# Window and global softmax attention over image tokens with depthwise convolution

A Trainium2 kernel in Tile, and a series of changes to it. Each change is traced through the code, then its result is given.

Each image passes through eight horizontal window units, eight vertical window units and two global units, with projections, a depthwise convolution and output products issued between them. TensorE writes score tiles into the single `all_scores` PSUM tile, ScalarE takes exponentials into three "pt" slots, and TensorE then forms weighted values and row sums, which VectorE normalises. Per-image work other than scores, exponentials and weighted values is a `Task` in a lane of `Flow`: `step` issues one scores group and one held values group, then fills the engines with waiting tasks by due date. `require` forces a task and its dependencies out where a unit needs them. Tile supplies the semaphores and slots, and `needs` and `after` order the issue of slot readers ahead of refills.

## The inputs

The reference program's inputs, by name, type and shape:

~~~text
x: float32 [8, 64, 64, 256]
L0_conv_w_qkv: float32 [256, 512]
L0_conv_b_qkv: float32 [512]
L0_conv_dw_kernel: float32 [3, 3, 256, 1]
L0_conv_dw_bias: float32 [256]
L0_conv_w_out: float32 [256, 256]
L0_conv_b_out: float32 [256]
L1_conv_wf: float32 [256, 32]
L1_conv_bf: float32 [32]
L1_conv_uf: float32 [1, 32]
L1_conv_wg: float32 [256, 32]
L1_conv_bg: float32 [32]
L1_conv_ug: float32 [1, 32]
L1_conv_wh: float32 [256, 32]
L1_conv_bh: float32 [32]
L1_conv_uh: float32 [1, 32]
L1_conv_wv: float32 [32, 256]
L1_conv_bv: float32 [256]
L1_conv_uv: float32 [1, 256]
L1_conv_gamma: float32 [1]
~~~

## The kernel

This version passes the check below. Parts that the changes do not touch are left out, as marked.

~~~python
from collections import defaultdict, deque
from contextlib import ExitStack
from functools import cache, partial
from types import SimpleNamespace
import concourse.bass as bass
import concourse.tile as tile
from concourse import mybir
from concourse._compat import with_exitstack
from concourse.masks import make_identity
F32 = mybir.dt.float32
I32 = mybir.dt.int32
AF = mybir.ActivationFunctionType
ALU = mybir.AluOpType
AX = mybir.AxisListType
P = 128
C = 256
H = W = 64
N = H * W
TB = 512
NB = N // TB
D = 32
NQ = P // D
L2_EPS = 1e-12
SUM_MAX, SUM_MIN = 1e20, 1e-20
def quad(r):
    return slice(r * D, (r + 1) * D)
HALVES = 2
QH = 5
HV = (3, 6)
SCORES, VALUES, PROD, TURN, DRAIN = 0.96, 0.88, 0.86, 0.65, 0.11
EXP, EVICT, COPY, VIEW = 1.8, 0.62, 0.52, 0.42
ADD, NORM, SWISH, TAP, CONTEXT = 2.36, 2.5, 1.15, 0.77, 1.85
PE_LAG, LAG = 0.28, 0.1
SHUFFLE, LOAD, HALO = 8.0, 4.5, 2.6
class Task:
    def __init__(self, pieces, due=0, needs=(), after=(), ready=0, bank=False):
        self.pieces, self.due, self.ready = deque(pieces), due, ready
        self.needs, self.after, self.bank = list(needs), list(after), bank
        self.done, self.end, self.first = False, 0.0, None
    def begin(self):
        return max((n.end for n in self.needs), default=0.0)
    def work(self, engine):
        return sum(d for _, chain in self.pieces for e, d in chain if e == engine)
class Flow:
    def __init__(self):
        self.t = 0
        self.clock = dict(pe=0.0, act=0.0, dve=0.0)
        self.lanes = dict(pe=[], turn=[], act=[], dve=[], sp=[])
        self.open = None
        self.held = None
        self.exp_end = 0.0
    def add(self, lane, *args, **kw):
        task = Task(*args, **kw)
        task.lane = lane
        self.lanes[lane].append(task)
        return task
    def run(self, task):
        fn, chain = task.pieces.popleft()
        fn()
        now = task.begin()
        if task.lane == "sp":
            now = max(now, self.clock["pe"])
        for engine, took in chain:
            if engine in self.clock:
                now = max(now, self.clock[engine])
                self.clock[engine] = now + took
            now += took + (PE_LAG if engine == "pe" else LAG)
        task.end = now
        if task.bank:
            self.open = task if task.pieces else None
        if not task.pieces:
            task.done = True
            self.lanes[task.lane].remove(task)
    def require(self, *tasks):
        for task in tasks:
            while not task.done:
                self.require(*task.needs, *task.after)
                self.run(task)
    def waiting(self, lane):
        return [
            k
            for k in self.lanes[lane]
            if self.t >= k.ready
            and all(n.done for n in k.needs)
            and all(n.done for n in k.after)
            and (not k.bank or self.open in (None, k))
        ]
    def fill_pe(self, late):
        limit = self.exp_end + LAG - DRAIN
        begun = self.clock["pe"]
        while True:
            now = self.clock["pe"]
            tasks = [k for k in self.waiting("pe") if k.begin() <= now + 0.1]
            if not tasks:
                return
            total, rate = 0.0, 0.0
            for k in sorted(tasks, key=lambda k: k.due):
                total += k.work("pe")
                rate = max(rate, total / max(1, k.due - self.t))
            goal = max(limit, min(begun, now) + rate) if now == begun else goal
            for k in sorted(tasks, key=lambda k: (k is not self.open, k.due)):
                chain = dict(k.pieces[0][1])
                if k.due > self.t and "act" in chain:
                    evicted = max(self.clock["act"], now + chain["pe"] + PE_LAG) + chain["act"]
                    if evicted > late:
                        continue
                if now + chain["pe"] / 2 > goal and k.due > self.t:
                    continue
                self.run(k)
                break
            else:
                return
    def fill_act(self, late):
        while True:
            now = self.clock["act"]
            tasks = [
                k for k in self.waiting("act")
                if k.due <= self.t or max(now, k.begin()) + k.pieces[0][1][0][1] <= late
            ]
            if not tasks:
                return
            self.run(min(tasks, key=lambda k: k.due))
    def fill_dve(self):
        until = self.clock["pe"]
        while self.clock["dve"] < until:
            now = self.clock["dve"]
            tasks = self.waiting("dve")
            ready = [k for k in tasks if k.begin() <= now + 0.05]
            if ready:
                self.run(min(ready, key=lambda k: k.due))
                continue
            soon = min(tasks, key=lambda k: k.begin(), default=None)
            if soon is None or soon.begin() >= until:
                return
            self.run(soon)
    def step(self, scores, values):
        c = self.clock
        if scores:
            scores()
            c["pe"] = max(c["pe"] + DRAIN, self.exp_end + LAG) + SCORES
            c["act"] = max(c["act"], c["pe"] + PE_LAG) + EXP
            before, self.exp_end = self.exp_end, c["act"]
        else:
            before = self.exp_end
            c["pe"] = self.exp_end = max(c.values()) + 3.0
        for task in sorted(self.waiting("turn"), key=lambda k: k.due):
            if task.begin() <= c["pe"] + 0.1:
                self.run(task)
        if self.held:
            self.held()
            c["pe"] = max(c["pe"] + DRAIN, before + LAG) + VALUES
        self.held = values
        late = self.exp_end + LAG + DRAIN + SCORES + PE_LAG
        self.fill_act(late - 0.7)
        self.fill_pe(late)
        self.fill_act(late)
        self.fill_dve()
        for task in self.waiting("sp"):
            if task.due <= self.t:
                self.run(task)
        self.t += 1
    def drain(self):
        while any(self.lanes.values()) or self.held:
            self.step(None, None)
def part_of(n, terms):
    w = TB // HALVES
    return n % terms, slice(n // terms * w, (n // terms + 1) * w)
def product(nc, out, lhsT, rhs, start=True, stop=True):
    for r in range(lhsT.shape[1] // D):
        nc.tensor.matmul(out[quad(r), :], lhsT=lhsT[:, quad(r)], rhs=rhs, start=start, stop=stop)
@with_exitstack
def tile_attention_blocks(
# ... lines 173 to 189 left out
):
    nc = tc.nc
    B = xT.shape[0]
    PSUM = bass.MemoryType.PSUM
    const = ctx.enter_context(tc.tile_pool(name="const", bufs=1))
    ps_mm = ctx.enter_context(tc.tile_pool(name="ps_mm", bufs=2, space=PSUM))
    def mm_tile(name):
        return ps_mm.tile([P, TB], F32, tag="mm", name=name)
    ident = const.tile([P, P], F32, name="ident")
    make_identity(nc, ident)
    ones = const.tile([P, P], F32, name="ones")
    nc.gpsimd.memset(ones, 1.0)
    wqkv_sb = const.tile([P, 2, 2 * C], F32, name="wqkv_sb")
    nc.sync.dma_start(out=wqkv_sb, in_=w_qkv.rearrange("(k p) m -> p k m", p=P))
    bqkv_sb = const.tile([P, 4], F32, name="bqkv_sb")
    nc.sync.dma_start(out=bqkv_sb, in_=b_qkv)
    dw_sb = const.tile([P, 2, 9], F32, name="dw_sb")
    nc.scalar.dma_start(out=dw_sb, in_=dw)
    nc.vector.tensor_scalar_mul(dw_sb, dw_sb, 1.0 / 6.0)
    dwb_sb = const.tile([P, 2], F32, name="dwb_sb")
    nc.scalar.dma_start(out=dwb_sb, in_=dw_bias)
    wout_sb = const.tile([P, 2, C], F32, name="wout_sb")
    nc.scalar.dma_start(out=wout_sb, in_=w_out.rearrange("(k p) m -> p k m", p=P))
    nc.vector.tensor_scalar_mul(wout_sb, wout_sb, 1.0 / 6.0)
    wcomb = const.tile([P, 2, 3 * D], F32, name="wcomb")
    bcomb = const.tile([P, 2], F32, name="bcomb")
    wv_sb = const.tile([P, NQ, C], F32, name="wv_sb")
    nc.gpsimd.memset(wv_sb, 0.0)
    bias_o = const.tile([P, 2], F32, name="bias_o")
    def second_layer_weights():
        prep_ctx = ExitStack()
        prep = prep_ctx.enter_context(tc.tile_pool(name="prep", bufs=2))
        def rows(ap, n, name):
            t = prep.tile([P, n], F32, name=name, bufs=1)
            nc.scalar.dma_start(out=t, in_=ap.to_broadcast([P, n]))
            return t
# ... lines 226 to 228 left out
        raw = prep.tile([P, 2, 3, D], F32, name="raw", bufs=1)
# ... lines 230 to 233 left out
        bout_c = prep.tile([P, 2], F32, name="bout_c", bufs=1)
        nc.scalar.dma_start(out=bout_c, in_=b_out)
        bv_c = prep.tile([P, 2], F32, name="bv_c", bufs=1)
        nc.scalar.dma_start(out=bv_c, in_=bv)
        b_raw = prep.tile([P, 2], F32, name="b_raw", bufs=1)
        nc.scalar.dma_start(out=b_raw, in_=bfgh)
        wv_raw = prep.tile([P, C], F32, name="wv_raw", bufs=1)
        for r in range(NQ):
            nc.scalar.dma_start(out=wv_raw[quad(r), :], in_=wv)
        def rsqrt_of(total, name):
            t = prep.tile([P, 1], F32, tag="sn_t", name=f"{name}_t")
            nc.vector.tensor_scalar_max(t, total, L2_EPS)
            nc.scalar.activation(t, t, AF.Sqrt)
            r = prep.tile([P, 1], F32, tag="sn_r", name=f"{name}_r")
            nc.vector.reciprocal(r, t)
            return r
        def inv_sigma(name, w3, u_r, kp):
            kc, n = len(w3), w3[0].shape[1]
            prod = prep.tile([P, C], F32, tag="sn_p", name=f"{name}_p")
# ... lines 253 to 255 left out
            a = prep.tile([P, 2], F32, tag="sn_a", name=f"{name}_a")
            nc.vector.tensor_reduce(a[:kp, :kc], pv, AX.X, ALU.add)
            a2 = prep.tile([P, 2], F32, tag="sn_a2", name=f"{name}_a2")
# ... lines 259 to 263 left out
            ss = prep.tile([P, 1], F32, tag="sn_s", name=f"{name}_s")
            nc.vector.tensor_reduce(ss, pa[:, :kc], AX.X, ALU.add)
            ra = rsqrt_of(ss, f"{name}_a")
            va = prep.tile([P, 2], F32, tag="sn_v", name=f"{name}_v")
            nc.vector.tensor_scalar_mul(va[:kp, :kc], a[:kp, :kc], ra[:kp])
            vb = prep.tile([P, 2, P], F32, tag="sn_vb", name=f"{name}_vb")
# ... lines 270 to 276 left out
            bs = prep.tile([P, C], F32, tag="sn_b", name=f"{name}_b")
# ... lines 278 to 283 left out
            sg = prep.tile([P, 1], F32, tag="sn_g", name=f"{name}_g")
            nc.vector.tensor_reduce(sg, prod[:, :n], AX.X, ALU.add)
            inv = prep.tile([P, 1], F32, tag="sn_i", name=f"{name}_i")
# ... lines 287 to 292 left out
        woutT = prep.tile([P, 2, C], F32, name="woutT", bufs=1)
# ... lines 294 to 332 left out
    seen = [const.tile([P, 2 * NB + 2, TB // D], F32, name=f"seen{i}") for i in range(2)]
    for t in seen:
        nc.gpsimd.memset(t, 1.0)
    def attention(images, load_x, out_rows, exact):
# ... lines 337 to 339 left out
        state = pools.enter_context(tc.tile_pool(name=f"state{sfx}", bufs=1))
        xpool = pools.enter_context(tc.tile_pool(name=f"xpool{sfx}", bufs=2))
        work = pools.enter_context(tc.tile_pool(name=f"work{sfx}", bufs=2))
        dram = pools.enter_context(
            tc.tile_pool(name=f"dram{sfx}", bufs=2, space=bass.MemoryType.DRAM)
        )
        ptp = pools.enter_context(tc.tile_pool(name=f"ptp{sfx}", bufs=3))
        ps_sc = pools.enter_context(tc.tile_pool(name=f"ps_sc{sfx}", bufs=1, space=PSUM))
        ps_av = pools.enter_context(tc.tile_pool(name=f"ps_av{sfx}", bufs=1, space=PSUM))
        qv = state.tile([P, NB, TB], F32, name="qv")
        kv = state.tile([P, NB, TB], F32, name="kv")
        act = [state.tile([P, 2, TB], F32, name=f"act{i}") for i in range(NB)]
        f4 = state.tile([P, N], F32, name="f4")
        gq = state.tile([P, 2, TB], F32, name="gq")
        h_sb = state.tile([P, N // P, D], F32, name="h_sb")
        all_scores = ps_sc.tile([P, NQ, TB], F32, name="s_all")
        def sc_tile(name):
            return all_scores
        def weights_of(sc, name, scale):
            pt = ptp.tile([P, NQ, TB], F32, tag="pt", name=name)
            nc.scalar.activation(pt, sc, AF.Exp, scale=scale)
            return pt
        def reciprocals(pz, rt, name):
            zt = work.tile([P, TB], F32, tag="zt", name=f"zt_{name}", bufs=1)
            nc.vector.transpose(zt, pz)
            z = zt.rearrange("p (b j) -> p b j", j=D)[:, :, 0]
            nc.vector.reciprocal(rt, z)
            rr = work.tile([P, TB], F32, tag="rr", name=f"rr_{name}", bufs=1)
            nc.vector.transpose(
                rr.rearrange("p (b j) -> p b j", j=D),
                rt.unsqueeze(2).to_broadcast([P, TB // D, D]),
            )
            return rr
        def negated_rows(negm, name):
            pm = mm_tile(f"pm_{name}")
            for r in range(NQ):
                for c in range(4):
                    nc.tensor.matmul(
                        pm[r * D : r * D + 1, c * P : (c + 1) * P],
                        lhsT=negm[:, c, r : r + 1],
                        rhs=ident,
                        start=True,
                        stop=True,
                    )
            nm = work.tile([P, TB], F32, tag="nm", name=f"nm_{name}", bufs=1)
            for r in range(NQ):
                row = slice(r * D, r * D + 1)
                nc.vector.tensor_copy(nm[row, :], pm[row, :])
            return nm
        def image(b):
            hv, qh, kh, kn, xt, vs, part = {}, {}, {}, {}, {}, {}, {}
            @cache
            def recs():
                return work.tile(
                    [P, 2 * NB + 2, TB // D], F32, tag="recs", name=f"recs_{b}", bufs=out_bufs
                )
            def note():
                for t, op in zip(seen, (ALU.max, ALU.min)):
                    nc.vector.tensor_tensor(t, t, recs(), op)
            def load(i):
                xt[i] = xpool.tile([P, 2, TB], F32, tag="x", name=f"x_{b}_{i}")
                nc.sync.dma_start(out=xt[i], in_=load_x(b, i))
            def project(i, m, n):
# ... lines 403 to 410 left out
                if n < 2 * HALVES - 1:
                    return
                bias = bqkv_sb[:, m : m + 1]
                if m == 0:
                    qh[i] = work.tile([P, TB], F32, tag="qh", name=f"qh_{b}_{i}", bufs=QH)
                    nc.scalar.activation(qh[i], pq, AF.Identity, bias=bias)
                elif m == 1:
                    for wq in range(2):
                        nc.scalar.activation(
                            qv.rearrange("p n (j i q) -> p n j i q", j=4, q=2)[
                                :, :, :, i * 8 : (i + 1) * 8, wq
                            ],
                            pq.rearrange("p (i n q j) -> p n j i q", i=8, n=NB, q=2)[
                                :, :, :, :, wq
                            ],
                            AF.Identity,
                            bias=bias,
                        )
                elif m == 2:
                    kh[i] = work.tile([P, TB], F32, tag="kh", name=f"kh_{b}_{i}", bufs=QH)
                    nc.scalar.activation(kh[i], pq, AF.Identity, bias=bias)
                else:
                    kn[i] = work.tile([P, TB], F32, tag="kn", name=f"kn_{b}_{i}", bufs=1)
                    nc.scalar.activation(kn[i], pq, AF.Identity, bias=bias)
                    nc.scalar.activation(
                        kv.rearrange("p n (r i w) -> p n r i w", r=NB, w=8)[:, :, i],
                        pq.rearrange("p (i n w) -> p n i w", i=8, n=NB),
                        AF.Identity,
                        bias=bias,
                    )
            def swish(i, half):
                k = (kn if half else kh)[i]
                t = work.tile([P, TB], F32, tag="relu", name=f"kt_{b}_{i}_{half}")
                nc.vector.tensor_scalar(t, k, 3.0, -3.0, ALU.min, ALU.max)
                v = state.tile(
                    [P, 10, W + 2], F32, tag=f"hv{half}", name=f"hv_{b}_{i}_{half}",
                    bufs=HV[half],
                )
# ... lines 449 to 460 left out
                if i:
                    before = hv[i - 1, half]
                    nc.gpsimd.tensor_copy(before[:, 9, 1 : W + 1], v[:, 1, 1 : W + 1])
                    nc.gpsimd.tensor_copy(v[:, 0, 1 : W + 1], before[:, 8, 1 : W + 1])
            def conv(i, half, taps):
                o = act[i][:, half, :].rearrange("p (r w) -> p r w", w=W)
                for tap in taps:
                    src = hv[i, half][:, tap // 3 : tap // 3 + 8, tap % 3 : tap % 3 + W]
                    wt = dw_sb[:, half, tap : tap + 1]
                    if tap == 0:
                        nc.scalar.activation(
                            o, src, AF.Identity, bias=dwb_sb[:, half : half + 1], scale=wt
                        )
                    else:
                        nc.vector.scalar_tensor_tensor(o, src, wt, o, ALU.mult, ALU.add)
            def sources(kind, i):
                return (qv[:, i, :], kv[:, i, :]) if kind else (qh[i], kh[i])
            def values(kind, i):
                k = sources(kind, i)[1]
                pt = mm_tile(f"pv_{b}_{kind}_{i}")
                for c in range(4):
                    cols = slice(c * P, (c + 1) * P)
                    product(nc, pt[:, cols], k[:, cols], ident)
                vs[kind, i] = work.tile([P, 4, P], F32, tag="vs", name=f"vs_{b}_{kind}_{i}")
                nc.scalar.copy(vs[kind, i], pt.rearrange("p (c d) -> p c d", c=4))
            def window_unit(kind, i):
                nm = f"{b}_{'hv'[kind]}{i}"
                u = {}
                def maxima():
                    q, k = sources(kind, i)
                    negm = work.tile([P, 4, NQ], F32, tag="negm", name=f"negm_{nm}")
                    for c in range(4):
                        sc = sc_tile(f"sm_{nm}_{c}")
                        for r in range(NQ):
                            nc.tensor.matmul(
                                sc[:, r, :], lhsT=q[quad(r), c * P : (c + 1) * P],
                                rhs=k[quad(r), :], start=True, stop=True,
                            )
                        nc.vector.tensor_reduce(negm[:, c, :], sc, AX.X, ALU.max, negate=True)
                    u["nm"] = negated_rows(negm, nm)
                def scores(c):
                    q, k = sources(kind, i)
                    if exact and c == 0:
                        maxima()
                    sc = sc_tile(f"s_{nm}_{c}")
                    for r in range(NQ):
                        nc.tensor.matmul(
                            sc[:, r, :], lhsT=k[quad(r), c * P : (c + 1) * P],
                            rhs=q[quad(r), :], start=True, stop=not exact,
                        )
                        if exact:
                            row = slice(r * D, r * D + 1)
                            nc.tensor.matmul(
                                sc[:, r, :], lhsT=ones[row, :], rhs=u["nm"][row, :],
                                start=False, stop=True,
                            )
                    u[c] = weights_of(sc, f"p_{nm}_{c}", D**-0.5)
                def weighted(c):
                    if c == 0:
                        u["num"] = ps_av.tile([P, TB], F32, tag="num", name=f"num_{nm}")
                    for r in range(NQ):
                        nc.tensor.matmul(
                            u["num"][quad(r), :], lhsT=vs[kind, i][:, c, quad(r)],
                            rhs=u[c][:, r, :], start=(c == 0), stop=(c == 3),
                        )
                def add():
                    u["acc"] = work.tile([P, NQ, TB], F32, tag="acc", name=f"acc_{nm}", bufs=1)
                    nc.vector.tensor_add(u["acc"], u.pop(0), u.pop(1))
                def sums(z):
                    if z == "acc":
                        u["sum"] = ps_av.tile([P, TB], F32, tag="sum", name=f"sum_{nm}")
                    pt = u.pop(z)
                    for r in range(NQ):
                        nc.tensor.matmul(
                            u["sum"][quad(r), :], lhsT=ones[:, :D], rhs=pt[:, r, :],
                            start=(z == "acc"), stop=(z == 3),
                        )
                def release():
                    u["num_sb"] = work.tile(
                        [P, TB], F32, tag="nums" if kind else "ctxh", name=f"nums_{nm}"
                    )
                    nc.scalar.copy(u["num_sb"], u["num"])
                def norm():
# ... lines 544 to 547 left out
                    if kind:
                        u["ctx"] = work.tile([P, NQ, P], F32, tag="shuf", name=f"shuf_{nm}")
                        via = dram.tile([P, NQ, P], F32, tag="via", name=f"via_{nm}")
# ... lines 551 to 556 left out
                def context():
                    a = act[i][:, kind, :]
                    if kind:
                        av = a.rearrange("p (s h m) -> p h s m", s=8, h=4)
                        ctx = u["ctx"].rearrange("p h (s m) -> p h s m", s=8)
                    else:
                        av, ctx = a, u["ctx"]
                    nc.vector.tensor_tensor(av, ctx, av, ALU.add)
                    r = work.tile([P, TB], F32, tag="relu", name=f"ct_{nm}")
                    nc.vector.tensor_scalar(r, a, 3.0, 0.0, ALU.add, ALU.max)
                    nc.vector.scalar_tensor_tensor(a, r, 6.0, a, ALU.min, ALU.mult)
# ... lines 568 to 571 left out
            def fgh_tile(name):
                return work.tile([P, TB], F32, tag="fgh", name=f"{name}_{b}")
# ... lines 574 to 609 left out
            def turn_h(z):
                ph = mm_tile(f"ph_{b}_{z}")
                for c in range(4):
                    cols = slice(c * P, (c + 1) * P)
                    nc.tensor.transpose(ph[:, cols], part["ht", z][:, cols], ident)
                nc.vector.tensor_copy(
                    h_sb[:, z * 16 : (z + 1) * 16, :].rearrange("p (r c) d -> p c r d", c=4),
                    ph.rearrange("p (c r d) -> p c r d", c=4, d=D),
                )
            def global_unit(z):
                nm = f"{b}_l{z}"
                u = {}
                def maxima():
                    m = work.tile([P, 4, NQ, NB], F32, tag="max", name=f"max_{nm}", bufs=1)
                    for c in range(4):
                        for i in range(NB):
                            sc = sc_tile(f"sm_{nm}_{c}_{i}")
                            for r in range(NQ):
                                nc.tensor.matmul(
                                    sc[:, r, :],
                                    lhsT=gq[quad(r), z, c * P : (c + 1) * P],
                                    rhs=f4[quad(r), i * TB : (i + 1) * TB],
                                    start=True, stop=True,
                                )
                            nc.vector.tensor_reduce(m[:, c, :, i], sc, AX.X, ALU.max)
                    negm = work.tile([P, 4, NQ], F32, tag="negm", name=f"negm_{nm}")
                    nc.vector.tensor_reduce(negm, m, AX.X, ALU.max, negate=True)
                    u["nm"] = negated_rows(negm, nm)
                def scores(c):
                    if exact and c == 0:
                        maxima()
                    sc = sc_tile(f"s_{nm}_{c}")
                    for r in range(NQ):
                        nc.tensor.matmul(
                            sc[:, r, :], lhsT=f4[quad(r), c * P : (c + 1) * P],
                            rhs=gq[quad(r), z, :], start=True, stop=not exact,
                        )
                        if exact:
                            row = slice(r * D, r * D + 1)
                            nc.tensor.matmul(
                                sc[:, r, :], lhsT=ones[row, :], rhs=u["nm"][row, :],
                                start=False, stop=True,
                            )
                    u[c] = weights_of(sc, f"p_{nm}_{c}", 1.0)
                def weighted(c):
                    if c == 0:
                        u["num"] = ps_av.tile([P, TB], F32, tag="num", name=f"num_{nm}")
                    for r in range(NQ):
                        nc.tensor.matmul(
                            u["num"][quad(r), :], lhsT=h_sb[:, c, :], rhs=u[c][:, r, :],
                            start=(c == 0), stop=(c == 4 * NB - 1),
                        )
                def add(c):
                    if c == 1:
                        u["acc"] = work.tile([P, NQ, TB], F32, tag="acc", name=f"acc_{nm}", bufs=1)
                        nc.vector.tensor_add(u["acc"], u.pop(0), u.pop(1))
                    else:
                        nc.vector.tensor_add(u["acc"], u["acc"], u.pop(c))
                def release():
                    u["num_sb"] = work.tile([P, TB], F32, tag="nums", name=f"nums_{nm}")
                    nc.scalar.copy(u["num_sb"], u["num"])
                def sums():
                    u["sum"] = ps_av.tile([P, TB], F32, tag="sum", name=f"sum_{nm}")
                    for r in range(NQ):
                        nc.tensor.matmul(
                            u["sum"][quad(r), :], lhsT=ones[:, :D], rhs=u["acc"][:, r, :],
                            start=True, stop=True,
                        )
                def norm():
                    rr = reciprocals(u["sum"], recs()[:, 2 * NB + z, :], nm)
                    nc.vector.tensor_mul(u["num_sb"], u["num_sb"], rr)
                    if z and not exact:
                        note()
                def result(r, m, n):
# ... lines 684 to 697 left out
                    if n == 3 * HALVES - 1:
                        ot = work.tile([P, TB], F32, tag="ot", name=f"ot_{nm}_{r}_{m}", bufs=out_bufs)
# ... lines 700 to 714 left out
        def place(u, kind):
            nonlocal t
            u.t, u.kind = t, kind
            units.append(u)
            t += u.steps
# ... lines 720 to 735 left out
        def in_turn(tag, task):
            task.after += last_users[tag][-1:]
        def weights_ready(t):
            task = Task([])
            task.done, task.step = True, t
            weights[t] = task
            return task
# ... lines 743 to 789 left out
        queues = defaultdict(list)
        def two_behind(tag, first, *last):
            queue = queues[tag]
            if len(queue) > 1:
                first.after += queue[-2]
            queue.append(last)
        loads = []
        def load(im, i, *tasks):
            task = flow.add("sp", [(partial(im.load, i), [("dma", LOAD)])], 0)
            if len(loads) > 1:
                task.after += loads[-2]
            loads.append(tasks)
            for k in tasks:
                k.needs.append(task)
        def product_pieces(f, n, *end):
            pieces = [(partial(f, k), [("pe", PROD / HALVES)]) for k in range(n * HALVES)]
            pieces[-1] = (pieces[-1][0], [("pe", PROD / HALVES), *end])
            return pieces
        for n, im in enumerate(ims):
            last = ims[n - 1] if n else None
            h, v, l = im.h, im.v, im.l
            near, far, sw, cv, pv = {}, {}, {}, {}, {}
            im.near, im.far = near, far
            for i in range(NB):
                u = h[i]
                after = [near[i - 1, 0], near[i - 1, 2]] if i else []
                after += [sw[i - QH, 0], pv[0, i - QH]] if i >= QH else []
                ready = max(0, (last.l[0].t if last else u.t) - 4)
                for m in (0, 2):
                    near[i, m] = flow.add(
                        "pe", product_pieces(partial(im.project, i, m), 2, ("act", EVICT)),
                        u.t - 1, [], after, ready, True,
                    )
                pv[0, i] = flow.add(
                    "pe", [(partial(im.values, 0, i), [("pe", PROD), ("act", COPY)])], u.t,
                    [near[i, 2]], [], max(0, u.t - 3), True,
                )
                for m in (1, 3):
                    after = [sw[i - 1, 1]] if m == 3 and i else []
                    ready, due = (last.l[0].t, last.l[0].t + 5 * i + 9 + 12 * (i >= HV[1])) if last else (0, u.t + 1)
                    end = (("act", 2 * (VIEW if m == 1 else EVICT)),)
                    far[i, m] = flow.add(
                        "pe", product_pieces(partial(im.project, i, m), 2, *end), due,
                        [], after, ready, True,
                    )
                for half in range(2):
                    due = u.t + 2 if not half else (last.l[0].t + 5 * i + 10 + 12 * (i >= HV[1])) if last else u.t + 6
                    sw[i, half] = flow.add(
                        "dve", [(partial(im.swish, i, half), [("dve", SWISH), ("dma", HALO)])],
                        due, [far[i, 3] if half else near[i, 2]],
                        [sw[k, half] for k in (i - 1,) if i]
                        + ([cv[i - HV[half], half]] if i >= HV[half] else []),
                    )
                    for k in [i - 1] * (i > 0) + [i] * (i == NB - 1):
                        due = (h[k].t if not half else v[k].t) + 8
                        tap = flow.add(
                            "act", [(partial(im.conv, k, half, (0,)), [("act", EVICT)])],
                            due - 5, [sw[k, half], sw[i, half]],
                            last.results[k] if last else [],
                        )
                        taps = [
                            (partial(im.conv, k, half, (q,)), [("dve", TAP)]) for q in range(1, 9)
                        ]
                        cv[k, half] = flow.add("dve", taps, due, [tap])
            for i in range(NB):
                pv[1, i] = flow.add(
                    "pe", [(partial(im.values, 1, i), [("pe", PROD), ("act", COPY)])], v[i].t,
                    [far[k, 3] for k in range(NB)], [], v[i].t - 3, True,
                )
# ... lines 859 to 867 left out
            for kind, k in (("f", 0), ("f", 1), ("h", 0), ("f", 2), ("f", 3), ("h", 1)):
# ... lines 869 to 877 left out
                else:
                    due = l[0].t + 16 * k - 1
                    ph[k] = flow.add(
                        "pe", product_pieces(partial(im.project_h, k), 2, ("act", EVICT)),
                        due, [context[z, i] for z in range(2) for i in range(4 * k, 4 * k + 4)],
                        after, 0, True,
                    )
                    order.append(ph[k])
                    turned[k] = flow.add(
                        "turn", [(partial(im.turn_h, k), [("pe", TURN), ("dve", TAP)])], due + 1, [ph[k]]
                    )
            for z, u in enumerate(l):
                for r in range(NQ):
                    im.results[z * NQ + r] = [
                        flow.add(
                            "pe", product_pieces(partial(u.result, r, m), 3, ("act", EVICT)),
                            u.t + u.steps + (12 + 4 * r if z else 6 + 6 * r) + 2 * m, [u.normed], [], 0, True,
                        )
                        for m in range(2)
                    ]
            for i in range(NB):
                h[i].ahead = {0: [near[i, 0], near[i, 2]]}
                v[i].ahead = {0: [*far.values()]}
                h[i].values, v[i].values = [pv[0, i]], [pv[1, i]]
                h[i].used, v[i].used = [context[0, i]], [v[i].normed]
                v[i].shuffled = [context[1, i]]
            l[0].ahead = {0: [pf[0], pf[1], turned[0]], 16: [pf[2], turned[1]], 24: [pf[3]]}
            l[1].ahead = {}
            for z, u in enumerate(l):
                u.values = []
                u.used = [k for r in range(NQ) for k in im.results[z * NQ + r]]
            if exact:
                l[0].ahead = {0: [*order, *turned.values()]}
        for k, u in enumerate(units):
            if u.kind:
                two_behind("ctxh" if u.kind == "h" else "nums", u.released, *u.used)
            if u.kind == "v":
                two_behind("shuf", u.normed, *u.shuffled)
        for n, im in enumerate(ims):
            for i in range(QH if n else 0, NB):
                more = [] if n else [im.far[i, 1], im.far[i, 3]]
                load(im, i, im.near[i, 0], im.near[i, 2], *more)
            if n + 1 < len(ims):
                nxt = ims[n + 1]
                load(nxt, 0, nxt.near[0, 0], nxt.near[0, 2])
                for i in range(NB):
                    load(nxt, i, nxt.far[i, 1], nxt.far[i, 3])
                    if i < QH - 1:
                        load(nxt, i + 1, nxt.near[i + 1, 0], nxt.near[i + 1, 2])
        def unit_scores(u, c):
            if u.kind:
                flow.require(*u.ahead.get(c, ()), *readers.pop(u.t + c - 3, ()))
            u.scores(c)
            if u.kind:
                weights[u.t + c].end = max(
                    flow.clock["act"], max(flow.clock["pe"], flow.exp_end) + SCORES + PE_LAG
                ) + EXP + LAG
        def unit_values(u, c, last):
            if c == 0 and u.kind:
                flow.require(*u.values, *([last.released] if last and last.kind else []))
            u.weighted(c)
        with tc.manual_schedule():
            last = None
            for u in units:
                for c in range(u.steps):
                    flow.step(partial(unit_scores, u, c), partial(unit_values, u, c, last))
                last = u
            flow.drain()
        pools.close()
    xv = xT.rearrange("b (k p) n -> b p k n", p=P)
# ... lines 948 to 954 left out
    check = ctx.enter_context(tc.tile_pool(name="check", bufs=1))
    lim = check.tile([P, 2], F32, name="lim")
# ... lines 957 to 962 left out
    total = check.tile([1, 1], F32, name="total")
    nc.vector.tensor_reduce(total, good[0:1, 0:2], AX.X, ALU.add)
    flag = check.tile([1, 1], I32, name="flag")
# ... lines 966 to 977 left out
def kernel(**inputs):
# ... lines 979 to 982 left out
    B = a["x"].shape[0]
    def columns(v, n):
        return v.reshape(n, P).T
# ... lines 986 to 1000 left out
        "uv": a["uv"],
        "gamma": a["gamma"].reshape(1, 1),
    }
    nc = bacc.Bacc("TRN2", target_bir_lowering=False, num_devices=1, dynamic_dma_scratch_size=1024)
    arrays, args = {}, []
    for name, v in laid.items():
        v = np.ascontiguousarray(v)
        arrays[f"in_{name}"] = v
        args.append(
            nc.dram_tensor(f"in_{name}", v.shape, mybir.dt.from_np(v.dtype), kind="ExternalInput").ap()
        )
    args.append(nc.dram_tensor("out_0", (B * C, N), F32, kind="ExternalOutput").ap())
# ... lines 1013 to 1015 left out
    out = np.asarray(r.results[0]["out_0"]).reshape(B, C, N)
    return np.ascontiguousarray(out.transpose(0, 2, 1)).reshape(B, H, W, C)
~~~

## The check

Each version is built for the chip and then run in the instruction-level simulator with its race detector on. The run must end, and the outputs must be finite and agree with the reference within bounds. A version can fail by a data race (a PSUM bank conflict among them), a semaphore race, a deadlock, NaN or inf, wrong values, a read of memory that it has not written, or a refusal by the build. The simulator fills memory that was never written with NaN and refuses most reads of bytes that still belong to an earlier tile. Tile gives a tile its slot at its first write; tiles of one tag take their slots in the order in which the code first writes them, while other ready work may be reordered; a deadlock over slots is found when the kernel is built.

## Change 1, to the kernel above

~~~diff
--- before.py
+++ after.py
@@ -812,9 +812,8 @@
             im.near, im.far = near, far
             for i in range(NB):
                 u = h[i]
-                after = [near[i - 1, 0], near[i - 1, 2]] if i else []
-                after += [sw[i - QH, 0], pv[0, i - QH]] if i >= QH else []
-                ready = max(0, (last.l[0].t if last else u.t) - 4)
+                after = [sw[i - 2, 0], pv[0, i - 2]] if i > 1 else []
+                ready = h[i - 1].t if i else max(0, u.t - 4)
                 for m in (0, 2):
                     near[i, m] = flow.add(
                         "pe", product_pieces(partial(im.project, i, m), 2, ("act", EVICT)),
~~~

The change makes each `near` task wait for `sw[i - 2, 0]` and `pv[0, i - 2]` from i = 2 on, and become ready at `h[i - 1].t` from i = 1 on. Two things are to be checked: whether all readers of a `qh` or `kh` slot are issued before the `near` task that refills it, and whether `xt[i]` still names a live "x" tile when `near[i, 0]` and `near[i, 2]` run, given the load order.

`qh` and `kh` keep `QH` = 5 slots, so index i refills the slot of i - 5. The scores of `h[i - 5]` read both tiles; `pv[0, i - 5]` and `sw[i - 5, 0]` also read `kh`. `fill_pe` opens `near[i, m]` only from `h[i - 1].t`, and `unit_scores` requires it at `h[i]`. By then the four score steps of `h[i - 5]` are issued, and `pv[0, i - 5]` was required one step after the first. `sw[i - 2, 0]` leads back through `sw[k, half] for k in (i - 1,)` to `sw[i - 5, 0]`. The next image's index 0 refills index 3: `load(nxt, 0, ...)` waits for `near[6, 0]` and `near[6, 2]`, themselves opened from `h[5].t`. Its indices 1 to 4 open only from `h` units of their own image, which follow the last image's; `near[7, m]` has brought out `sw[5, 0]`, and the "ctxh" queue of `two_behind` brings out `sw[6, 0]` and `sw[7, 0]` through the contexts.

"x" has two slots. Each load waits for all tasks of the load two before it, so the loads form two chains with one unfinished load each. At any load at most one other "x" tile has readers to come. A `far` load that replaces `xt[i]` brings the same `load_x(b, i)`, and `near[i, m]`, reading it later, keeps its slot held.

Verdict: it passes the check.

Result: the version passed the check.

## Change 2, to the kernel above

This one passes the check and is taken as given; a later change starts from it.

~~~diff
--- before.py
+++ after.py
@@ -833,12 +833,11 @@
                         [], after, ready, True,
                     )
                 for half in range(2):
-                    due = u.t + 2 if not half else (last.l[0].t + 5 * i + 10 + 12 * (i >= HV[1])) if last else u.t + 6
+                    due = u.t + 2 if not half else (last.l[0].t + 8 * i + 10) if last else u.t + 6
                     sw[i, half] = flow.add(
                         "dve", [(partial(im.swish, i, half), [("dve", SWISH), ("dma", HALO)])],
                         due, [far[i, 3] if half else near[i, 2]],
-                        [sw[k, half] for k in (i - 1,) if i]
-                        + ([cv[i - HV[half], half]] if i >= HV[half] else []),
+                        [cv[i - HV[half], half]] if i >= HV[half] else [],
                     )
                     for k in [i - 1] * (i > 0) + [i] * (i == NB - 1):
                         due = (h[k].t if not half else v[k].t) + 8
~~~

## Change 3, on top of change 2

~~~diff
--- before.py
+++ after.py
@@ -25,8 +25,7 @@
 def quad(r):
     return slice(r * D, (r + 1) * D)
 HALVES = 2
-QH = 5
-HV = (3, 6)
+HV = (3, 5)
 SCORES, VALUES, PROD, TURN, DRAIN = 0.96, 0.88, 0.86, 0.65, 0.11
 EXP, EVICT, COPY, VIEW = 1.8, 0.62, 0.52, 0.42
 ADD, NORM, SWISH, TAP, CONTEXT = 2.36, 2.5, 1.15, 0.77, 1.85
@@ -58,8 +57,6 @@
         fn, chain = task.pieces.popleft()
         fn()
         now = task.begin()
-        if task.lane == "sp":
-            now = max(now, self.clock["pe"])
         for engine, took in chain:
             if engine in self.clock:
                 now = max(now, self.clock[engine])
@@ -391,7 +388,7 @@
             @cache
             def recs():
                 return work.tile(
-                    [P, 2 * NB + 2, TB // D], F32, tag="recs", name=f"recs_{b}", bufs=out_bufs
+                    [P, 2 * NB + 2, TB // D], F32, tag="recs", name=f"recs_{b}", bufs=1
                 )
             def note():
                 for t, op in zip(seen, (ALU.max, ALU.min)):
@@ -412,7 +409,7 @@
                     return
                 bias = bqkv_sb[:, m : m + 1]
                 if m == 0:
-                    qh[i] = work.tile([P, TB], F32, tag="qh", name=f"qh_{b}_{i}", bufs=QH)
+                    qh[i] = work.tile([P, TB], F32, tag="qh", name=f"qh_{b}_{i}")
                     nc.scalar.activation(qh[i], pq, AF.Identity, bias=bias)
                 elif m == 1:
                     for wq in range(2):
@@ -427,7 +424,7 @@
                             bias=bias,
                         )
                 elif m == 2:
-                    kh[i] = work.tile([P, TB], F32, tag="kh", name=f"kh_{b}_{i}", bufs=QH)
+                    kh[i] = work.tile([P, TB], F32, tag="kh", name=f"kh_{b}_{i}")
                     nc.scalar.activation(kh[i], pq, AF.Identity, bias=bias)
                 else:
                     kn[i] = work.tile([P, TB], F32, tag="kn", name=f"kn_{b}_{i}", bufs=1)
@@ -812,9 +809,8 @@
             im.near, im.far = near, far
             for i in range(NB):
                 u = h[i]
-                after = [near[i - 1, 0], near[i - 1, 2]] if i else []
-                after += [sw[i - QH, 0], pv[0, i - QH]] if i >= QH else []
-                ready = max(0, (last.l[0].t if last else u.t) - 4)
+                after = [sw[i - 2, 0], pv[0, i - 2]] if i > 1 else []
+                ready = h[i - 1].t if i else max(0, u.t - 4)
                 for m in (0, 2):
                     near[i, m] = flow.add(
                         "pe", product_pieces(partial(im.project, i, m), 2, ("act", EVICT)),
@@ -826,7 +822,7 @@
                 )
                 for m in (1, 3):
                     after = [sw[i - 1, 1]] if m == 3 and i else []
-                    ready, due = (last.l[0].t, last.l[0].t + 5 * i + 9 + 12 * (i >= HV[1])) if last else (0, u.t + 1)
+                    ready, due = (last.l[0].t + 8 * i, last.l[0].t + 8 * i + 9) if last else (0, u.t + 1)
                     end = (("act", 2 * (VIEW if m == 1 else EVICT)),)
                     far[i, m] = flow.add(
                         "pe", product_pieces(partial(im.project, i, m), 2, *end), due,
@@ -890,7 +886,7 @@
                     im.results[z * NQ + r] = [
                         flow.add(
                             "pe", product_pieces(partial(u.result, r, m), 3, ("act", EVICT)),
-                            u.t + u.steps + (12 + 4 * r if z else 6 + 6 * r) + 2 * m, [u.normed], [], 0, True,
+                            u.t + u.steps + 6 + (4 if z else 6) * r + 2 * m, [u.normed], [], 0, True,
                         )
                         for m in range(2)
                     ]
@@ -913,7 +909,7 @@
             if u.kind == "v":
                 two_behind("shuf", u.normed, *u.shuffled)
         for n, im in enumerate(ims):
-            for i in range(QH if n else 0, NB):
+            for i in range(1 if n else 0, NB):
                 more = [] if n else [im.far[i, 1], im.far[i, 3]]
                 load(im, i, im.near[i, 0], im.near[i, 2], *more)
             if n + 1 < len(ims):
@@ -921,8 +917,6 @@
                 load(nxt, 0, nxt.near[0, 0], nxt.near[0, 2])
                 for i in range(NB):
                     load(nxt, i, nxt.far[i, 1], nxt.far[i, 3])
-                    if i < QH - 1:
-                        load(nxt, i + 1, nxt.near[i + 1, 0], nxt.near[i + 1, 2])
         def unit_scores(u, c):
             if u.kind:
                 flow.require(*u.ahead.get(c, ()), *readers.pop(u.t + c - 3, ()))
@@ -1000,7 +994,7 @@
         "uv": a["uv"],
         "gamma": a["gamma"].reshape(1, 1),
     }
-    nc = bacc.Bacc("TRN2", target_bir_lowering=False, num_devices=1, dynamic_dma_scratch_size=1024)
+    nc = bacc.Bacc("TRN2", target_bir_lowering=False, num_devices=1)
     arrays, args = {}, []
     for name, v in laid.items():
         v = np.ascontiguousarray(v)
~~~

The change cuts the `qh`, `kh`, `hv1` and `recs` buffers, retimes the `near`, `far` and result tasks, reorders the loads, and restores the default DMA scratch size. Two things are to be checked: whether all pools fit in SBUF beside that scratch, and whether the new load order gives every load an "x" slot and every `project` a live `xt[i]`.

Counted per partition, the scratch grows from 1,024 bytes to the 16 KiB that the Trainium skill, "SBUF — State Buffer", reserves: 15,360 more per partition. Three `qh` and three `kh` slots of 2,048, an `hv1` slot of 2,656 and, with `out_bufs` at 2, a `recs` slot of 1,152 return 16,096. Each load still waits for the tasks of the load two before, so at most one other "x" tile has readers to come, and two slots serve.

`recs` now has one slot. Image 0's tile is in use until `l[1]`'s `norm` calls `note()`. The load for `far[1, m]` waits for the next image's `near` tasks of index 0, ready at `h[0].t - 4`, yet `far[1, m]` is due at `last.l[0].t + 17`. Units are placed whole and `l[0]` takes 32 steps, so these times fit only if `h[0]` precedes `l[0]`.

Its `nc.vector.reciprocal` into image 1's `recs` waits for image 0's slot. Behind it in the in-order VectorE queue stand `l[0]`'s `add(c)` calls, which release "pt" tiles. The three "pt" slots fill, exponentials stop, `l[1]`'s `norm` is never reached, and the slot is never freed.

Verdict: it deadlocks.

Result: the version deadlocked.

~~~text
DeadlockException: Deadlock detected!
Tile recs_1_3004 (needed by I-3007, InstReciprocal from kernel.py::363) is waiting for a slot of tag 'recs' of pool 'work' (bufs=1); all of that tag's slots are held by recs_0_674.
Tile p_0_l0_5_3087 (needed by I-3088, InstActivation from kernel.py::357) is waiting for a slot of tag 'pt' of pool 'ptp' (bufs=3); all of that tag's slots are held by p_0_l0_2_2983, p_0_l0_3_3015, p_0_l0_4_3044.
Tile x_1_3_3208 (needed by I-3209, InstDMACopy from kernel.py::398) is waiting for a slot of tag 'x' of pool 'xpool' (bufs=2); all of that tag's slots are held by x_1_1_2793, x_1_2_3038.
If the tiles on a line above must be live at the same time, raise bufs= for their tag or give some of them another tag.
  line 1006, in kernel: with tile.TileContext(nc) as tc:
~~~

## Change 4, to the kernel above

~~~diff
--- before.py
+++ after.py
@@ -26,6 +26,7 @@
     return slice(r * D, (r + 1) * D)
 HALVES = 2
 QH = 5
+AHEAD = 8
 HV = (3, 6)
 SCORES, VALUES, PROD, TURN, DRAIN = 0.96, 0.88, 0.86, 0.65, 0.11
 EXP, EVICT, COPY, VIEW = 1.8, 0.62, 0.52, 0.42
@@ -75,6 +76,8 @@
         for task in tasks:
             while not task.done:
                 self.require(*task.needs, *task.after)
+                if task.bank and self.open not in (None, task):
+                    self.require(self.open)
                 self.run(task)
     def waiting(self, lane):
         return [
@@ -93,11 +96,13 @@
             tasks = [k for k in self.waiting("pe") if k.begin() <= now + 0.1]
             if not tasks:
                 return
-            total, rate = 0.0, 0.0
-            for k in sorted(tasks, key=lambda k: k.due):
-                total += k.work("pe")
-                rate = max(rate, total / max(1, k.due - self.t))
-            goal = max(limit, min(begun, now) + rate) if now == begun else goal
+            if now == begun:
+                total, rate = 0.0, 0.0
+                soon = [k for k in self.lanes["pe"] + self.lanes["turn"] if k.due < self.t + AHEAD]
+                for k in sorted(soon, key=lambda k: k.due):
+                    total += k.work("pe")
+                    rate = max(rate, total / max(1, k.due - self.t))
+                goal = max(limit, begun + rate)
             for k in sorted(tasks, key=lambda k: (k is not self.open, k.due)):
                 chain = dict(k.pieces[0][1])
                 if k.due > self.t and "act" in chain:
@@ -412,7 +417,7 @@
                     return
                 bias = bqkv_sb[:, m : m + 1]
                 if m == 0:
-                    qh[i] = work.tile([P, TB], F32, tag="qh", name=f"qh_{b}_{i}", bufs=QH)
+                    qh[i] = work.tile([P, TB], F32, tag="qh", name=f"qh_{b}_{i}")
                     nc.scalar.activation(qh[i], pq, AF.Identity, bias=bias)
                 elif m == 1:
                     for wq in range(2):
@@ -427,7 +432,7 @@
                             bias=bias,
                         )
                 elif m == 2:
-                    kh[i] = work.tile([P, TB], F32, tag="kh", name=f"kh_{b}_{i}", bufs=QH)
+                    kh[i] = work.tile([P, TB], F32, tag="kh", name=f"kh_{b}_{i}")
                     nc.scalar.activation(kh[i], pq, AF.Identity, bias=bias)
                 else:
                     kn[i] = work.tile([P, TB], F32, tag="kn", name=f"kn_{b}_{i}", bufs=1)
@@ -814,7 +819,7 @@
                 u = h[i]
                 after = [near[i - 1, 0], near[i - 1, 2]] if i else []
                 after += [sw[i - QH, 0], pv[0, i - QH]] if i >= QH else []
-                ready = max(0, (last.l[0].t if last else u.t) - 4)
+                ready = max(0, (last.l[0].t if last else u.t) - 4, h[i - QH].t + 4 if i >= QH else 0)
                 for m in (0, 2):
                     near[i, m] = flow.add(
                         "pe", product_pieces(partial(im.project, i, m), 2, ("act", EVICT)),
~~~

The change gives `qh` and `kh` the `work` pool's default buffer count, adds a ready bound to `near`, paces `fill_pe` with `AHEAD`, and makes `require` finish `self.open` first. Two things are to be checked: whether `require(self.open)` always terminates with its dependencies issued in order, and whether a `qh` or `kh` slot's readers are all issued before the `near` task that refills it.

`fill_pe` opens a bank task only after `waiting` has found its `needs` and `after` done. `require(self.open)` therefore only issues the remaining pieces, and the last sets `self.open` to None. The required task's own dependencies come before that check, so this place holds.

`qh` and `kh` now have the two slots of `work`, but `near[i, m]` still waits for readers five back, `i - QH`. Below i = 5 its `after` holds only the `near` tasks of i - 1, and a later image's are ready from `last.l[0].t - 4`, which leaves room for no more than `h[0]` ahead of `l[0]`'s 32 steps. The load of `far[5, m]`, due at `last.l[0].t + 34`, waits for those of index 4, so index 3 is issued with `h[1]`'s scores still to come.

The slots then hold `qh[1]` and `qh[2]`. The activation into `qh[3]` waits for `h[1]`'s scores to finish with `qh[1]`. Under `tc.manual_schedule()` ScalarE issues its instructions in the order written, so later exponentials stand behind it. Score matmuls share the one `all_scores` and wait for those exponentials, so `h[1]` is never reached. `kh` has the same fault, but `near[3, 0]` evicts before `near[3, 2]`.

Verdict: it deadlocks.

Result: the version deadlocked.

~~~text
DeadlockException: Deadlock detected!
Tile x_1_4_3683 (needed by I-3684, InstDMACopy from kernel.py::406) is waiting for a slot of tag 'x' of pool 'xpool' (bufs=2); all of that tag's slots are held by x_1_3_3490, x_1_6_3577.
Tile qh_1_3_3601 (needed by I-3602, InstActivation from kernel.py::421) is waiting for a slot of tag 'qh' of pool 'work' (bufs=2); all of that tag's slots are held by qh_1_1_2937, qh_1_2_3367.
If the tiles on a line above must be live at the same time, raise bufs= for their tag or give some of them another tag.
  line 1018, in kernel: with tile.TileContext(nc) as tc:
~~~
